# A change to a kernel

A Trainium2 kernel in raw Bass for eight cores. Each change is traced through the code before it is run; then its result is given, and at the end why.

## The inputs

From the reference program:

~~~python
kernel_name = 'mk_sandwich_d2_jaxref_r8_2bdd86'
~~~

The reference program's inputs, by name, type and shape, before any split over the cores:

~~~text
L0_attn_x: float32 [8, 512, 128]
L0_attn_Wq: float32 [128, 128]
L0_attn_gq: float32 [128]
L0_attn_bq: float32 [128]
L0_attn_Wk: float32 [128, 128]
L0_attn_gk: float32 [128]
L0_attn_bk: float32 [128]
L0_attn_Wv: float32 [128, 128]
L0_attn_gv: float32 [128]
L0_attn_bv: float32 [128]
L0_attn_Wp: float32 [128, 128]
L0_attn_bp: float32 [128]
L0_ffn_gate_w: float32 [16, 128]
L0_ffn_w1: float32 [16, 64, 128]
L0_ffn_w2: float32 [16, 128, 64]
L0_ffn_sfc1: float32 [256, 128]
L0_ffn_sfc2: float32 [256, 128]
L0_ffn_sfc3: float32 [128, 256]
L1_attn_W_Q: float32 [128, 128]
L1_attn_W_K: float32 [128, 128]
L1_attn_W_V: float32 [128, 128]
L1_attn_W_K_prime: float32 [128, 128]
L1_attn_W_O: float32 [128, 128]
L1_attn_alpha: float32 []
L1_ffn_wqkv: float32 [2, 128, 1536]
L1_ffn_q_scale: float32 [2, 64]
L1_ffn_k_scale: float32 [2, 64]
L1_ffn_wo: float32 [2, 512, 128]
L1_ffn_ln_g: float32 [2, 128]
L1_ffn_ln_b: float32 [2, 128]
L1_ffn_w1: float32 [2, 128, 682]
L1_ffn_b1: float32 [2, 682]
L1_ffn_w2: float32 [2, 341, 128]
L1_ffn_b2: float32 [2, 128]
~~~

## The kernel

This version passes the check below. Parts that the changes do not touch are left out, as marked.

~~~python
from contextlib import ExitStack
import numpy as np
import concourse.bass as bass
from concourse import mybir
ALU = mybir.AluOpType
ACT = mybir.ActivationFunctionType
AX = mybir.AxisListType
F32 = mybir.dt.float32
F32R = mybir.dt.float32r
BF16 = mybir.dt.bfloat16
U32 = mybir.dt.uint32
P = 128
B, N, D = 8, 512, 128
T = N // P
TILES = B * T
# ... lines 16 to 19 left out
NEG = -1e30
EXPERTS, HID_E, SHARED = 16, 64, 256
UNITS = SHARED // P + EXPERTS * HID_E // P
HEADS, HD = 16, 8
G = HEADS // 4
LAYERS, LH, LD = 2, 8, 64
INNER = LH * LD
PAIRS = LH // 2
BACK = 64
HID_F = 341
FF = [(0, 128), (128, 128), (256, HID_F - 256)]
def build(nc, x, wl0, gb, bp, gate, ew_a, ew_u, ew_d, wl1, alpha, wqkv, qks, wo, lngb, fw1, fb1, fw2, fb2,
          c_mat, c_sel, c_band, c_small, c_rot, out):
    ctx = ExitStack()
    with ctx:
        def sb(name, shape, dt=F32):
            return ctx.enter_context(nc.sbuf_tensor(name, shape, dt))
        def signal(name):
            return ctx.enter_context(nc.semaphore(name))
        ps = ctx.enter_context(nc.psum_tensor("ps", [P, 8, 512], F32))
        arena = ctx.enter_context(nc.sbuf_tensor("arena", [P, 8192], F32))
        arena2 = ctx.enter_context(nc.sbuf_tensor("arena2", [P, TILES * (D + 1)], F32))
        def part(start, *dims, arena=arena):
            names = "abcdef"[:len(dims)]
            size = int(np.prod(dims))
            flat = arena[:, start:start + size]
            if len(dims) == 1:
                return flat
            return flat.rearrange(f"p ({' '.join(names)}) -> p {' '.join(names)}", **dict(zip(names, dims)))
# ... lines 49 to 55 left out
        w1_in = part(3 * 4 * N + 1408, 3, D)
# ... lines 57 to 59 left out
        wqkv_sb = sb("wqkv_sb", [P, LAYERS, 3, INNER])
        qks_sb = sb("qks_sb", [P, LAYERS, 2, LD])
        wo_sb = sb("wo_sb", [P, LAYERS, PAIRS, D])
        lngb_sb = sb("lngb_sb", [P, LAYERS, 2])
        fw1_sb = sb("fw1_sb", [P, LAYERS, 2 * HID_F])
        fb1_sb = sb("fb1_sb", [P, LAYERS, 2, 3])
        fw2_sb = sb("fw2_sb", [P, LAYERS, 3, D])
        fb2_sb = sb("fb2_sb", [P, LAYERS, D])
        mats = sb("mats", [P, 4, P])
        ident, shift, carry, blocks = (mats[:, i, :] for i in range(4))
# ... lines 70 to 77 stand in the diff
        calm = sb("calm", [P, N], BF16)
        iota = small[:, 16:32]
        one_at_hd, zero = small[:, 48:80], small[:, 80:81]
        one = small[:, 17:18]
        q_low, k_low, kp_low, k_one, kp_one = (small[:, 32 + i:33 + i] for i in range(5))
        rot_in = part(3 * 4 * N + 384, 4, T, LD)
        rot = sb("rot", [P, LAYERS, 4, T, LD])
        x_rest = part(0, REST, D)
        xn_all = part(0, TILES, D + 1, arena=arena2)
# ... lines 87 to 91 left out
        wcov = part(0, 3, D)
# ... lines 93 to 95 left out
        sig = part(2048, 3, N, arena=arena2)
# ... lines 97 to 102 left out
        xT = sb("xT", [P, N])
        hT = sb("hT", [P, N])
# ... lines 105 to 122 left out
        disp_T = sb("disp_T", [3 * EXPERTS, N], BF16)
        act_h = sb("act_h", [P, 2, N])
        hid = sb("hid", [P, 2, N])
        cov = hid[:, 1, 0:D + 1]
        vv, vvw = hid[:, 0, 0:D], hid[:, 0, D:2 * D]
        rnd = sb("rnd", [P, 2, N], F32R)
        q_max = sb("q_max", [P, 2, N], F32R)
        q_exp = sb("q_exp", [P, 2, N], F32R)
        kk = sb("kk", [P, 2, 2, N], F32R)
        v_aug = sb("v_aug", [P, T, HEADS, 32])
        mx = sb("mx", [P, 2, T, P], F32R)
        prob = part(0, 3, 4, N)
        oT = sb("oT", [P, N])
# ... lines 136 to 138 left out
        sq = part(0, 2, INNER)
        ssq = sb("ssq", [P, 2, LH])
        rn = sb("rn", [P, T, 2, LH])
        ra = part(1024, LH, LD)
# ... lines 143 to 151 stand in the diff
        half_st = sb("half_st", [P, 2, 2, 6])
        l_mx = sb("l_mx", [P, LH])
        l_sc = sb("l_sc", [P, 2, LH])
# ... lines 155 to 162 stand in the diff
        s_w = {use: signal(f"s_w_{use}") for use in ("norm", "moe", "staged", "heads", "local")}
        c_moe = signal("c_moe")
        c_heads = signal("c_heads")
# ... lines 166 to 185 left out
        s_var = signal("s_var")
        s_rstd = signal("s_rstd")
        s_rows = signal("s_rows")
# ... lines 189 to 195 stand in the diff
        a_turned = signal("a_turned")
        a_cols = signal("a_cols")
        s_sig = signal("s_sig")
# ... lines 199 to 232 left out
        l_v = signal("l_v")
        l_ss = signal("l_ss")
        l_rnk = signal("l_rnk")
        l_rnq = signal("l_rnq")
        l_qprod = signal("l_qprod")
        l_qrow = signal("l_qrow")
        l_kread = signal("l_kread")
        l_krow = signal("l_krow")
        l_qps = signal("l_qps")
# ... lines 242 to 247 stand in the diff
        l_r = signal("l_r")
        l_pn = signal("l_pn")
        l_pps = signal("l_pps")
        l_pT_in = signal("l_pT_in")
        l_pv = signal("l_pv")
# ... lines 253 to 264 left out
        LOADS = {
            "norm": [(gb_sb[:], gb), (bp_sb[:], bp)],
            "moe": [(gate_sb[:], gate), (sel_f, c_sel), (wa_sb[:], ew_a), (wu_sb[:], ew_u), (wd_sb[:], ew_d)],
            "staged": [(band_f, c_band), (rot_in, c_rot), (qks_sb[:], qks), (w1_in, wl1[:, 0:3, :]),
# ... lines 269 to 284 left out
        ALL_FIVE = -(-2 * (EXPS - EXP_AFTER) // 3) * 3
        def exp_bank(m):
            return m % 3 if m < ALL_FIVE else (m - ALL_FIVE) % 5
# ... lines 288 to 304 stand in the diff
            return [(l, s - l * LAYER_SLOTS) for s in range(-LEAD, (LAYERS - 1) * LAYER_SLOTS + LAST)
                    for l in range(LAYERS) if -LEAD <= s - l * LAYER_SLOTS < LAST]
        HALF_DONE = (HALF_FF[0] + 3, HALF_FF[1] + 4)
# ... lines 308 to 315 stand in the diff
            if what:
                return 5 + 4 * l + (2 if l + 1 < LAYERS else 1) * h
            return 3 + h if l == 0 else 2 + 4 * l + 2 * h
# ... lines 319 to 323 left out
        def _(sp):
            def store_out():
                for h in range(2):
                    half = slice(2 * h, 2 * h + 2)
                    sp.wait_ge(s_final, h + 1)
                    sp.dma_start(out_rows[:, half, :], xc[:, half, :]).then_inc(s_out, 16)
            sp.dma_start(x_in[:, :, :], x[:, 0:T, :]).then_inc(p_own, 16)
            for c in range(CHUNKS):
                r = slice(c * CHUNK, (c + 1) * CHUNK)
                sp.dma_start(x_rest[:, r, :], x[:, T + c * CHUNK:T + (c + 1) * CHUNK, :]).then_inc(p_rest[c], 16)
# ... lines 334 to 339 stand in the diff
        def _(pool):
            pool.memset(calm[:, :], 0.0)
            pool.memset(xn_all[:, :, D:D + 1], 1.0)
# ... lines 343 to 346 left out
            for c in range(CHUNKS):
                r = slice(c * CHUNK, (c + 1) * CHUNK)
# ... lines 349 to 351 left out
                pool.tensor_tensor(r_nm[:, r], r_mv[:, r, 0], r_rs[:, r], ALU.mult)
                pool.drain()
                pool.tensor_scalar(r_nm[:, r], r_nm[:, r], -1.0, None, ALU.mult).then_inc(p_rstd, 1)
# ... lines 355 to 358 left out
            pool.tensor_copy(ident_bf[:, :], ident)
            pool.tensor_copy(sel[:, :, :], sel_f[:, :, :]).then_inc(c_moe, 1)
            for k in range(1, 3):
                pool.wait_ge(a_var, k)
# ... lines 363 to 369 stand in the diff
            pool.drain()
            pool.memset(hT[64:P, 0:1], 0.0)
            pool.drain().then_inc(s_zero, 1)
# ... lines 373 to 376 left out
            pool.tensor_scalar(alpha_sb[:, 1:2], alpha_sb[:, 0:1], -1.0, 1.0, ALU.mult, ALU.add)
            pool.drain().then_inc(c_heads, 1)
            def rstd(k, m=T):
                dst = ln_rs2 if k in (2, 4) else ln_rs
                pool.wait_ge(s_var, k)
                pool.tensor_tensor(dst[:, 0:m], ln_ve[:, 0:m], half_neg[:, 0:m], ALU.pow).then_inc(s_rstd, 1)
# ... lines 383 to 389 stand in the diff
            H = LD // 2
            for l in range(LAYERS):
                for i in range(2):
                    sc = qks_sb[:, l, i, :].unsqueeze(1).to_broadcast([P, T, LD])
                    pool.tensor_tensor(rot[:, l, 2 * i, :, :], rot_in[:, 2 * i, :, :], sc, ALU.mult)
                    for a in range(2):
                        pool.tensor_tensor(rot[:, l, 2 * i + 1, :, a * H:(a + 1) * H],
                                           rot_in[:, 2 * i + 1, :, a * H:(a + 1) * H],
                                           qks_sb[:, l, i, (1 - a) * H:(2 - a) * H].unsqueeze(1)
                                           .to_broadcast([P, T, H]), ALU.mult)
# ... lines 400 to 402 left out
            def inverse_norms(l, t, c):
                pool.wait_ge(l_ss, l * T + t + 1)
                pool.tensor_tensor(rn[:, t, c, :], ssq[:, c, :], half_neg[:, 0:LH], ALU.pow)\
                    .then_inc((l_rnq, l_rnk)[c], 1)
            def q_rows(l, t):
                i = l * T + t + 1
                pool.wait_ge(l_qprod, i)
# ... lines 410 to 426 stand in the diff
                t = tile_in(n, PROJECT + 3)
                if t is not None:
                    inverse_norms(l, t, 0)
                t = tile_in(n, PROJECT + 4)
                if t is not None:
                    q_rows(l, t)
                if n in HALF_START:
                    rstd(half_norm_no(l, HALF_START.index(n)), 2)
                if l == LAYERS - 1 and n in HALF_DONE:
                    rstd(half_norm_no(l, HALF_DONE.index(n)) + 1, 2)
        @block.scalar
        def _(act):
# ... lines 439 to 444 left out
            act.copy(xT[:, :], ps[:, 0, :]).then_inc(p_cols, 1)
            for c in range(CHUNKS - 1):
                act.wait_ge(p_rstd, c + 2)
                for t in range(c * CHUNK, (c + 1) * CHUNK):
                    act.activation(xn_all[:, T + t, 0:D], x_rest[:, t, :], ACT.Identity, bias=r_nm[:, t:t + 1],
                                   scale=r_rs[:, t:t + 1]).then_inc(p_rows, 1)
            act.wait_ge(p_gram, 1)
            act.activation(cov[:, :], ps[:, 4, 0:D + 1], ACT.Copy, scale=1.0 / (B * N)).then_inc(p_cov, 1)
            act.wait_ge(p_h, 3)
            act.wait_ge(n_aff, 1)
            for i in (2, 0, 1):
                act.activation(sig[:, i, :], ps[:, 1 + i, :], ACT.Sigmoid,
                               bias=bn[:, 3, i:i + 1], scale=bn[:, 2, i:i + 1]).then_inc(s_sig, 1)
            act.wait_ge(a_turned, 1)
            act.copy(v_rows.rearrange("p t d -> p (t d)"), ps[:, 3, :]).then_inc(a_cols, 1)
            act.wait_ge(s_vvwps, 1)
            act.copy(vvw[:, :], ps[:, 4, P:2 * P]).then_inc(s_vvw, 1)
            def columns(k, dst):
                act.wait_ge(s_turned, k)
                act.copy(dst, ps[:, 0, :]).then_inc(s_cols, 1)
            act.wait_ge(a_turned, 2)
            act.copy(xT[:, :], ps[:, 0, :]).then_inc(a_cols, 1)
            act.wait_ge(s_top, 1)
            act.activation(top_w[:, 0, :], top_d[:, :], ACT.Sigmoid, scale=-1.0)
            act.activation(top_w[:, 1, :], top_d[:, :], ACT.Sigmoid).then_inc(s_topw, 1)
            for n in range(UNITS):
                if n == 2:
                    act.wait_ge(s_dispps, 1)
                    act.copy(disp_T[:, :], ps[0:3 * EXPERTS, 5, :]).then_inc(s_dispT, 1)
# ... lines 474 to 478 left out
            def rounded(i):
# ... lines 480 to 482 left out
                act.activation(rnd[:, i % 2, :], ps[:, proj_bank(i), :], ACT.Identity,
                               bias=(0.0, k_one, kp_one)[KINDS[i % 3]]).then_inc(s_rnd, 1)
            def shifts(s):
                act.wait_ge(s_mps, s + 1)
                act.copy(q_exp[:, s % 2, :], ps[:, 7, :]).then_inc(s_shift, 1)
            def exps(e):
                w, jp = divmod(e, 2)
                if jp == 0 and w >= 3:
                    act.wait_ge(s_pv, 2 * (w - 2))
                for i in range(2):
                    m = 2 * e + i
                    act.wait_ge(s_sps, m + 1)
                    act.activation(prob[:, w % 3, 2 * jp + i, :], ps[:, exp_bank(m), :], ACT.Exp,
                                   scale=HD ** -0.5).then_inc(s_exp, 1)
# ... lines 497 to 500 left out
            act.copy(v_aug[:, :, :, 0:HD], ps[:, 7, :].rearrange("p (t h d) -> p t h d", t=T, d=HD))\
                .then_inc(s_vaug, 1)
            for k in range(BODIES):
                e, s, r = k - EXP_AFTER, k // STEP - 1, k % STEP
                if 0 <= e < EXPS:
                    exps(e)
# ... lines 507 to 510 left out
                if r == 4 and s >= 1:
                    act.wait_ge(s_pv, 8 * s)
                    if s >= 2:
# ... lines 514 to 520 stand in the diff
                act.wait_ge(s_turned, turn_no(l, 0, h))
                act.copy(hT[0:64, H2 * h:H2 * h + H2], ps[0:64, sum_bank[h], H2:N])
                w = H2 - h
                act.copy(hT[64:P, H2 * h + 1:H2 * h + 1 + w], ps[64:P, sum_bank[h], H2:H2 + w])\
                    .then_inc(s_cols, 1)
            def normed_columns(l, h):
                act.wait_ge(s_turned, turn_no(l, 1, h))
                act.activation(xT[:, H2 * h:H2 * h + H2], ps[:, sum_bank[h], 0:H2], ACT.Identity,
                               bias=lngb_sb[:, l, 1:2], scale=lngb_sb[:, l, 0:1]).then_inc(s_cols, 1)
            def gelu(l, h, c):
# ... lines 531 to 534 left out
                act.activation(act_h[0:m, i % 2, 0:H2], ps[0:m, up_bank[h] + c % 2, 0:H2], ACT.Gelu,
                               bias=fb1_sb[0:m, l, 1, c:c + 1]).then_inc(f_act, 1)
# ... lines 537 to 543 left out
            def values(l, t):
                i = l * T + t + 1
                act.wait_ge(l_qkv, 3 * i)
# ... lines 547 to 583 stand in the diff
                if t is not None:
                    turned_q(l, t)
# ... lines 586 to 598 stand in the diff
                    columns_late(l, 1)
                t = tile_in(n, PROJECT)
                if t is not None:
                    squares(l, t)
                t = tile_in(n, PROJECT + 1)
                if t is not None:
                    values(l, t)
                for h, m in ((0, n - HALF_FF[0]), (1, n - HALF_FF[1])):
                    if m == 0:
                        normed_columns(l, h)
                    if m == (1, 2)[h]:
                        gelu(l, h, 0)
# ... lines 611 to 617 stand in the diff
        @block.vector
        def _(dve):
            H = LD // 2
            def moments(src, var):
# ... lines 622 to 627 left out
                dve.tensor_scalar(ln_ve[:, :], ln_mv[:, :, 1], EPS, None, ALU.add).then_inc(var, 1)
            def normed(src, dst, rows=None):
                for t in range(T):
                    tile = dve.tensor_scalar(dst[:, t, :], src[:, t, :], ln_mv[:, t, 0:1], ln_rs2[:, t:t + 1],
                                             ALU.subtract, ALU.mult)
# ... lines 633 to 635 left out
            def residual_norm(k, src, x_old, shifted, x_new, dst, var, rstd, rows):
                moments(src, var)
                for t in range(T):
                    dve.scalar_tensor_tensor(shifted[:, t, :], src[:, t, :], ln_mv[:, t, 0:1], x_old[:, t, :],
                                             ALU.subtract, ALU.mult, accum_out=ln_cov[:, t:t + 1])
                dve.drain()
                dve.tensor_scalar(ln_cov[:, :], ln_cov[:, :], 2.0 / D, None, ALU.mult)
                dve.drain()
                dve.wait_ge(rstd, k)
                dve.scalar_tensor_tensor(ln_ve[:, :], ln_rs[:, :], -EPS, ln_cov[:, :], ALU.mult, ALU.add)
                dve.drain()
                dve.tensor_tensor(ln_ve[:, :], ln_ve[:, :], ln_rs[:, :], ALU.mult)
                dve.drain()
                dve.tensor_tensor(ln_ve[:, :], ln_ve[:, :], x_vk[:, :], ALU.add).then_inc(var, 1)
                for t in range(T):
                    dve.scalar_tensor_tensor(shifted[:, t, :], src[:, t, :], ln_rs[:, t:t + 1], x_old[:, t, :],
                                             ALU.mult, ALU.add)
                dve.tensor_tensor(ln_nm[:, :], ln_mv[:, :, 0], ln_rs[:, :], ALU.mult)
                dve.drain()
                dve.tensor_tensor(ln_mv[:, :, 0], ln_nm[:, :], x_mu[:, :], ALU.add)
# ... lines 656 to 660 left out
                dve.tensor_scalar(x_vk[:, :], ln_ve[:, :], 1.0, None, ALU.add)
# ... lines 662 to 667 left out
            def rest_stats(c):
# ... lines 669 to 676 left out
                dve.tensor_scalar(r_ve[:, r], r_mv[:, r, 1], EPS, None, ALU.add).then_inc(p_var, 1)
            dve.wait_ge(p_rstd, 1)
            for t in range(T):
                dve.tensor_scalar(xn_all[:, t, 0:D], x_in[:, t, :], ln_mv[:, t, 0:1], ln_rs[:, t:t + 1],
                                  ALU.subtract, ALU.mult).then_inc(p_rows, 1)
# ... lines 682 to 684 left out
            for t in range((CHUNKS - 1) * CHUNK, REST):
                dve.tensor_scalar(xn_all[:, T + t, 0:D], x_rest[:, t, :], r_rs[:, t:t + 1], r_nm[:, t:t + 1],
                                  ALU.mult, ALU.add).then_inc(p_last, 1)
# ... lines 688 to 690 left out
            dve.tensor_tensor(wcov[:, :, :], ps[:, 5, 0:3 * D].rearrange("p (i d) -> p i d", i=3), w0[:, 0:3, :],
                              ALU.mult).then_inc(p_prod, 1)
# ... lines 693 to 699 left out
            dve.tensor_scalar(bn[:, 0, :], bn[:, 0, :], 0.0, EPS, ALU.max, ALU.add).then_inc(n_var, 1)
# ... lines 701 to 707 left out
            dve.tensor_tensor(vv[:, :], ps[:, 4, 0:P], blocks, ALU.mult).then_inc(s_vv, 1)
            dve.wait_ge(s_sig, 3)
            dve.tensor_tensor(sig[:, 0, :], sig[:, 0, :], sig[:, 1, :], ALU.mult).then_inc(s_qk, 1)
# ... lines 711 to 758 left out
            def parts(i):
# ... lines 760 to 766 left out
                dve.scalar_tensor_tensor(dst, rnd[:, i % 2, :], (q_low, k_low, kp_low)[kind],
                                         ps[:, proj_bank(i), :], ALU.mult, ALU.add).then_inc(s_part, 1)
            def maxima(n):
# ... lines 770 to 774 left out
                dve.tensor_reduce(mx[:, s % 2, qt, c:c + 1], ps[:, 3 + n % 3, :], AX.X, ALU.max,
                                  negate=True).then_inc(s_amax, 1)
            def output(s):
# ... lines 778 to 786 left out
                if a == 1:
                    first, second = (o_nrm[:, i, :, :].rearrange("p (t j) d -> p t (j d)", t=T) for i in range(2))
# ... lines 789 to 804 left out
            def half_moments(l, h):
# ... lines 806 to 813 left out
                dve.tensor_scalar(ln_ve[:, 0:2], ln_mv[:, 0:2, 1], EPS, None, ALU.add).then_inc(s_var, 1)
# ... lines 815 to 823 left out
            def hidden(l, h, c):
# ... lines 825 to 828 left out
                dve.scalar_tensor_tensor(hid[0:m, i % 2, 0:H2], ps[0:m, up_bank[h] + c % 2, H2:N],
                                         fb1_sb[0:m, l, 0, c:c + 1], act_h[0:m, i % 2, 0:H2],
                                         ALU.add, ALU.mult).then_inc(f_hid, 1)
            def ff_rows(l, h):
                src, dst = (v[:, 2 * h:2 * h + 2, :] for v in (rows_of[l], rows_of[l + 1]))
                dve.tensor_tensor(dst, src, fb2_sb[:, l, :].unsqueeze(1).to_broadcast([P, 2, D]), ALU.add)
                dve.drain()
                dve.wait_ge(f_down, chunk_no(l, h, 2) + 1)
                dve.tensor_tensor(dst, dst, ps[:, sum_bank[h], 0:H2].rearrange("p (t d) -> p t d", t=2), ALU.add)
                if l + 1 < LAYERS:
# ... lines 839 to 841 left out
            def sums(l, t):
                i = l * T + t + 1
                dve.wait_ge(l_sq, 2 * i)
                if i >= 2:
                    dve.wait_ge(l_rnq, i - 1)
                dve.tensor_reduce(ssq[:, :, :], sq[:, :, :].rearrange("p i (h d) -> p i h d", d=LD), AX.X, ALU.add)
                dve.drain()
                dve.tensor_scalar(ssq[:, :, :], ssq[:, :, :], 1e-24, None, ALU.max).then_inc(l_ss, 1)
            def rotated(l, t, c):
# ... lines 851 to 854 left out
                pa, pb = (rq[:, i, :].rearrange("p (h d) -> p h d", d=LD) for i in range(2)) if c == 0 else (ra, rb)
                src = ps[:, c, :].rearrange("p (h d) -> p h d", d=LD)
                cos = rot[:, l, 2 * c, t, :].unsqueeze(1).to_broadcast([P, LH, LD])
                dve.tensor_tensor(pa, src, cos, ALU.mult)
                for a in range(2):
                    sin = rot[:, l, 2 * c + 1, t, a * H:(a + 1) * H].unsqueeze(1).to_broadcast([P, LH, H])
                    last = dve.tensor_tensor(pb[:, :, a * H:(a + 1) * H], src[:, :, (1 - a) * H:(2 - a) * H], sin,
                                             ALU.mult)
                if c == 0:
                    last.then_inc(l_qprod, 1)
                else:
                    dve.drain()
                    dve.tensor_tensor(ra[:, :, :], ra[:, :, :], rb[:, :, :], ALU.add).then_inc(l_kread, 1)
            def scaled_k(l, t):
                i = l * T + t + 1
                dve.wait_ge(l_rnk, i)
                if i >= 2:
                    dve.wait_ge(l_kps, i - 1)
# ... lines 873 to 892 stand in the diff
                    dve.bn_stats(ln_st[:, i, :], y[:, 2 * h + i, :])
                dve.drain()
# ... lines 895 to 897 left out
                dve.tensor_scalar(ln_ve[:, 0:2], ln_mv[:, 0:2, 1], EPS, None, ALU.add).then_inc(s_var, 1)
            def last_added(h):
                half = slice(2 * h, 2 * h + 2)
                dve.wait_ge(s_rstd, half_norm_no(LAYERS - 1, h) + 1)
                for i in range(2):
                    dve.tensor_scalar(xn[:, 2 * h + i, :], y[:, 2 * h + i, :], ln_mv[:, i, 0:1],
                                      ln_rs[:, i:i + 1], ALU.subtract, ALU.mult)
                dve.drain()
                dve.tensor_tensor(xc[:, half, :], xc[:, half, :], xn[:, half, :], ALU.add).then_inc(s_final, 1)
            def output_added(l, t):
                dve.wait_ge(l_wo, l * T + t + 1)
                dve.tensor_tensor(rows_of[l][:, t, :], rows_of[l][:, t, :], ps[:, wo_bank(t), 0:D], ALU.add)\
                    .then_inc(l_res, 1)
# ... lines 911 to 920 stand in the diff
                t = tile_in(n, PROJECT + 1)
                if t is not None:
                    rotated(l, t, 1)
                t = tile_in(n, PROJECT + 2)
                if t is not None:
                    sums(l, t)
                t = tile_in(n, PROJECT + 3)
                if t is not None:
                    rotated(l, t, 0)
                t = tile_in(n, PROJECT + 4)
                if t is not None:
                    scaled_k(l, t)
                if n in HALF_START:
                    dve.drain()
                    half_moments(l, HALF_START.index(n))
                if n - 1 in HALF_START:
                    half_normed(l, HALF_START.index(n - 1))
# ... lines 938 to 945 left out
                if l == LAYERS - 1:
# ... lines 947 to 951 left out
        def _(pe):
            def turn(src, dst, rows=None, count=0):
                for t in range(T):
                    if rows:
                        pe.wait_ge(rows, count + (t + 1))
                    last = pe.transpose(dst[:, t * P:(t + 1) * P], src[:, t, :], ident)
                return last
            def stir(bank, times):
                for _ in range(times):
                    pe.matmul(ps[:, bank, :], calm[:, 0:P], calm[:, :], start=True, stop=True)
# ... lines 962 to 1099 left out
            def weigh(w, h):
# ... lines 1101 to 1105 left out
                for j in range(4):
                    last = pe.matmul(ps[32 * j:32 * j + 32, 6, half], v_aug[:, kt, 4 * (s // 2) + j, :],
                                     prob[:, w % 3, j, half], start=(kt == 0 and h == 0), stop=(kt == T - 1),
                                     skip_group_check=True)
# ... lines 1110 to 1161 left out
            def turn_half(l, what, h):
                k = turn_no(l, what, h)
                src = (rows_of[l], xn)[what]
                for i in range(2):
                    pe.wait_ge(s_rows, tiles_before(k) + i + 1)
                    o = H2 * (1 - what) + P * i
                    last = pe.transpose(ps[:, sum_bank[h], o:o + P], src[:, 2 * h + i, :], ident)
                last.then_inc(s_turned, 1)
            def project(l, t, c):
                i = l * T + t + 1
                if i >= 2:
                    pe.wait_ge((l_qprod, l_kread, l_v)[c], i - 1)
                pe.matmul(ps[:, c, :], hT[:, t * P:(t + 1) * P], wqkv_sb[:, l, c, :],
                          start=True, stop=True).then_inc(l_qkv, 1)
            def turn_q_or_k(l, t, c):
# ... lines 1177 to 1232 stand in the diff
                if t == 0:
                    pe.wait_ge(l_kread, l * T + T)
                elif wo_bank(t) == wo_bank(t - 1):
                    pe.wait_ge(l_res, l * T + t)
                for a in range(PAIRS):
                    last = pe.matmul(ps[:, wo_bank(t), 0:D], l_oT[:, a, :], wo_sb[:, l, a, :],
                                     start=(a == 0), stop=(a == PAIRS - 1))
                last.then_inc(l_wo, 1)
# ... lines 1241 to 1262 left out
            def ff_down(l, h, c):
                i, m = chunk_no(l, h, c), FF[c][1]
                pe.wait_ge(f_hid, i + 1)
                for t in range(2):
                    last = pe.matmul(ps[:, sum_bank[h], t * P:(t + 1) * P], hid[0:m, i % 2, t * P:(t + 1) * P],
                                     fw2_sb[0:m, l, c, :], start=(c == 0 and t == 0), stop=(c == 2),
                                     skip_group_check=True)
                last.then_inc(f_down, 1)
# ... lines 1271 to 1290 stand in the diff
                if n == -LEAD:
                    turn_half(l, 0, 0)
                if n == LATE:
                    turn_half(l, 0, 1)
                t = tile_in(n, PROJECT - 1)
                if t is not None:
                    pe.wait_ge(s_cols, turn_no(l, 0, t // 2))
                    project(l, t, 1)
                t = tile_in(n, PROJECT)
                if t is not None:
                    project(l, t, 0)
                t = tile_in(n, PROJECT + 1)
                if t is not None:
# ... lines 1304 to 1306 left out
                if n in HALF_START:
                    shift_upper(l, HALF_START.index(n))
                    if l == LAYERS - 1 and n == HALF_START[1]:
                        stir(5, 8)
                for h, m in ((0, n - HALF_FF[0]), (1, n - HALF_FF[1])):
                    if m == 0:
                        turn_half(l, 1, h)
                        if l == LAYERS - 1 and h == 1:
# ... lines 1315 to 1324 left out
def rotary_tables():
    half = np.arange(0, LD, 2, dtype=np.float32)
    inv_freq = (np.float32(1.0) / np.float32(10000.0) ** (half / np.float32(LD))).astype(np.float32)
    t = np.arange(N, dtype=np.float32)
    freqs = (t[:, None] * inv_freq[None, :]).astype(np.float32)
    freqs = np.concatenate([freqs, freqs], axis=-1)
    base = (half + np.float32(0.4 * LD)) / np.float32(1.4 * LD)
    power = (t - N // 2) / np.float32(32.0)
    scale = base[None, :] ** power[:, None]
    scale = np.concatenate([scale, scale], axis=-1)
    sign = np.where(np.arange(LD) < LD // 2, -1.0, 1.0).astype(np.float32)
    cos, sin = np.cos(freqs), np.sin(freqs) * sign
    tables = np.stack([cos * scale, sin * scale, cos / scale, sin / scale])
    return tables.astype(np.float32).reshape(4, T, P, LD).transpose(2, 0, 1, 3)
def constants():
    mats = np.zeros((P, 4, P), np.float32)
    mats[:, 0] = np.eye(P)
    mats[:, 1] = np.eye(P, k=1)
    mats[P - 1, 2, 0] = 1.0
    mats[:, 3] = np.kron(np.eye(HEADS), np.ones((HD, HD))) * HD ** -0.5
# ... lines 1345 to 1352 stand in the diff
    small[:, 16:32] = np.arange(16)
    r = np.arange(P) % 32
    small[:, 32] = np.where((r >= 16) & (r < 24), -1.0, 0.0)
    for i in range(2):
        small[:, 33 + i] = np.where((r >= 8) & (r < 16), -1.0, 0.0) + (r == 24 + i)
        small[:, 35 + i] = r == 24 + i
    return [mats, sel, band.astype(np.float32), small, rotary_tables()]
def kernel(**inputs):
    import concourse.bacc as bacc
    from concourse.bass_utils import run_bass_kernel_spmd
    i = {k: np.asarray(v) for k, v in inputs.items()}
    L0, F0, L1, F1 = "L0_attn_", "L0_ffn_", "L1_attn_", "L1_ffn_"
    def cat(parts, axis=1):
        return np.concatenate(parts, axis=axis)
    def rows(v, shape):
        return np.broadcast_to(v, shape)
    fb1 = np.zeros((LAYERS, 2, 3 * P), np.float32)
    fb1[:, :, 0:HID_F] = i[F1 + "b1"].reshape(LAYERS, 2, HID_F)
    fw2 = np.zeros((LAYERS, 3 * P, D), np.float32)
    fw2[:, 0:HID_F] = i[F1 + "w2"]
    arrays = {
        "wl0": np.stack([i[L0 + w].T for w in ("Wq", "Wk", "Wv", "Wp")], axis=1),
        "gb": np.stack([i[L0 + w] for w in ("gq", "bq", "gk", "bk", "gv", "bv")], axis=1),
# ... lines 1376 to 1381 left out
        "wl1": np.stack([i[L1 + w].T for w in ("W_Q", "W_K", "W_K_prime", "W_V", "W_O")], axis=1),
        "alpha": rows(i[L1 + "alpha"].reshape(1, 1), (P, 1)),
        "wqkv": i[F1 + "wqkv"].reshape(LAYERS, D, 3, INNER).transpose(1, 0, 2, 3),
        "qks": rows(np.stack([i[F1 + "q_scale"], i[F1 + "k_scale"]], axis=1)[None], (P, LAYERS, 2, LD)),
        "wo": i[F1 + "wo"].reshape(LAYERS, PAIRS, P, D).transpose(2, 0, 1, 3),
        "lngb": np.stack([i[F1 + "ln_g"], i[F1 + "ln_b"]], axis=1).transpose(2, 0, 1),
        "fw1": i[F1 + "w1"].transpose(1, 0, 2),
        "fb1": fb1.reshape(LAYERS, 2, 3, P).transpose(3, 0, 1, 2),
        "fw2": fw2.reshape(LAYERS, 3, P, D).transpose(2, 0, 1, 3),
        "fb2": rows(i[F1 + "b2"][None], (P, LAYERS, D)),
# ... lines 1392 to 1394 left out
    arrays = {k: np.ascontiguousarray(a) for k, a in arrays.items()}
    tiles = i[L0 + "x"].reshape(B, T, P, D)
    cores = []
    for c in range(B):
        mine_first = tiles[[c] + [b for b in range(B) if b != c]].reshape(TILES, P, D)
        cores.append({"x": np.ascontiguousarray(mine_first.transpose(1, 0, 2)), **arrays})
# ... lines 1401 to 1407 left out
~~~

## The check

Each version is built for the chip and then run in the instruction-level simulator with its race detector on. The run must end, and the outputs must be finite and agree with the reference within bounds. A version can fail by a data race, a semaphore race, a deadlock, NaN or inf, wrong values, a read of memory that it has not written, or a refusal by the build. The simulator fills memory that was never written with NaN and refuses most reads of bytes that still belong to an earlier tile.

## Change 1, to the kernel above

~~~diff
--- before.py
+++ after.py
@@ -70,8 +70,8 @@
         ident_bf = sb("ident_bf", [P, P], BF16)
         sel_f = part(REST * D, 8, P)[0:3 * EXPERTS]
         sel = sb("sel", [3 * EXPERTS, 8, P], BF16)
-        band_f = part(3 * 4 * N, 2, BACK + P)
-        band = sb("band", [P, 2, BACK + P], BF16)
+        band_f = part(3 * 4 * N, 2, P)
+        band = sb("band", [P, 2, P], BF16)
         small = sb("small", [P, 81])
         half_neg = small[:, 0:16]
         ident_r = sb("ident_r", [P, P], F32R)
@@ -143,9 +143,10 @@
         rb = part(1536, LH, LD)
         qk_rows = part(2048, 2, INNER)
         v_rows = part(3072, T, D)
-        q_bd = part(0, LH, N, arena=arena2)
+        qT = part(0, 2, PAIRS, P, arena=arena2)
+        v_mix = part(1024, T, INNER, arena=arena2)
         rq = wa_sb[:, 0:2 * INNER // P, :].rearrange("p (i a) c -> p i (a c)", i=2)
-        kT = part(3072, PAIRS, N)
+        kT = sb("kT", [P, PAIRS, (T + 1) * P])
         v_loc = part(5120, T, INNER)
         rows_of = (y, o_rows, y)
         scratch = sb("scratch", [P, 1])
@@ -155,8 +156,8 @@
         l_nb = sb("l_nb", [P, LH])
         l_sum = sb("l_sum", [P, LH])
         l_rec = sb("l_rec", [P, LH])
-        l_p = sb("l_p", [P, LH, 2 * P])
-        l_pT = part(7168, 2, 2, 2, P)
+        l_p = sb("l_p", [P, LH, P])
+        l_pT = part(3072, 2, PAIRS, P, arena=arena2)
         l_oT = oT[:, :].rearrange("p (a n) -> p a n", a=PAIRS)
         s_small = signal("s_small")
         s_w0 = signal("s_w0")
@@ -189,7 +190,6 @@
         s_turned = signal("s_turned")
         s_cols = signal("s_cols")
         s_vone = signal("s_vone")
-        s_qzero = signal("s_qzero")
         a_var = signal("a_var")
         a_rstd = signal("a_rstd")
         a_rows = signal("a_rows")
@@ -242,6 +242,7 @@
         l_kps = signal("l_kps")
         l_qT = signal("l_qT")
         l_kT = signal("l_kT")
+        l_mix = [signal(f"l_mix{t}") for t in range(T)]
         l_s = signal("l_s")
         l_max = signal("l_max")
         l_exp = signal("l_exp")
@@ -288,17 +289,17 @@
         KINDS = (1, 0, 2)
         def proj_bank(i):
             return i if i < 2 else 7
-        ALL_PAIRS = T * PAIRS
-        LAG = 2
-        PROJECT = -2 * PAIRS + 2 - LAG
+        TILE = 4
+        PROJECT = -2 * TILE
         TURN = PROJECT + 5
-        OUTPUT = PAIRS + LAG + 1
-        HALF_START = (2 * PAIRS + LAG + 2, 4 * PAIRS + LAG + 2)
+        PROBS = 2
+        WEIGH = TILE
+        OUTPUT = TILE + 2
+        HALF_START = (2 * TILE + 3, 4 * TILE + 3)
         HALF_FF = (HALF_START[0] + 2, HALF_START[1] + 2)
         LEAD, LATE = 1 - PROJECT, -3
         LAST = HALF_FF[1] + 6
-        LAYER_SLOTS = 29
-        FIRST_PROBS = {max(0, PAIRS * t + TURN + 1 - LAG): t for t in range(T)}
+        LAYER_SLOTS = 28
         H2 = N // 2
         sum_bank, up_bank = (0, 7), (1, 3)
         def timetable():
@@ -308,8 +309,10 @@
         def half_norm_no(l, h):
             return 5 + 2 * l + (h if l + 1 < LAYERS else 2 * h)
         def tile_in(n, first):
-            t, r = divmod(n - first, PAIRS)
+            t, r = divmod(n - first, TILE)
             return t if r == 0 and 0 <= t < T else None
+        def half_no(l, t, e):
+            return 2 * (l * T + t) + e + 1
         def wo_bank(t):
             return 1 if t < 2 else 7
         def turn_no(l, what, h):
@@ -334,6 +337,12 @@
             for use, loads in LOADS.items():
                 for dst, src in loads:
                     sp.dma_start(dst, src).then_inc(s_w[use], 16)
+            for l in range(LAYERS):
+                for t in range(T):
+                    sp.wait_ge(l_v, l * T + t + 1)
+                    sp.dma_start(v_mix[0:64, t, :], v_loc[0:64, t, :]).then_inc(l_mix[t], 16)
+                    if t + 1 < T:
+                        sp.dma_start(v_mix[64:P, t + 1, :], v_loc[64:P, t, :]).then_inc(l_mix[t + 1], 16)
             store_out()
             sp.wait_ge(s_out, 32)
         @block.gpsimd
@@ -363,7 +372,6 @@
                 pool.tensor_tensor((ln_rs, ln_rs2)[k - 1][:, :], ln_ve[:, :], half_neg[:, 0:T], ALU.pow).then_inc(a_rstd, 1)
             pool.wait_ge(s_w["staged"], LOADED["staged"])
             pool.wait_ge(s_disp, 1)
-            pool.memset(l_p[:, :, :], 0.0)
             pool.memset(mx[:, :, :, :].bitcast(F32), 0.0)
             pool.tensor_copy(ident_r[:, :], ident)
             pool.memset(waug[:, :, :, :, :, :], 0.0)
@@ -383,7 +391,8 @@
             pool.tensor_tensor(v_aug[:, :, :, :].rearrange("p t h c -> p (t h) c"),
                                one_at_hd.unsqueeze(1).to_broadcast([P, T * HEADS, 32]),
                                zero.unsqueeze(2).to_broadcast([P, T * HEADS, 32]), ALU.add).then_inc(s_vone, 1)
-            pool.memset(q_bd[:, :, :], 0.0).then_inc(s_qzero, 1)
+            pool.memset(kT[:, :, 64:P], 0.0)
+            pool.memset(v_mix[:, 0, :], 0.0)
             rstd(1)
             rstd(2)
             pool.tensor_copy(band[:, :, :], band_f[:, :, :])
@@ -410,17 +419,16 @@
                 if i >= 2:
                     pool.wait_ge(l_qps, i - 1)
                 pool.tensor_tensor(qk_rows[:, 0, :], rq[:, 0, :], rq[:, 1, :], ALU.add).then_inc(l_qrow, 1)
-            def norm_probs(l, n):
-                t, a = divmod(n, PAIRS)
-                lo = P if t == 0 else BACK
-                r = slice(2 * a, 2 * a + 2)
-                pool.wait_ge(l_r, l * ALL_PAIRS + n + 1)
-                pool.tensor_tensor(l_p[:, r, lo:2 * P], l_p[:, r, lo:2 * P],
-                                   l_rec[:, r].unsqueeze(2).to_broadcast([P, 2, 2 * P - lo]), ALU.mult)\
+            def norm_probs(l, t, e):
+                pool.wait_ge(l_r, half_no(l, t, e))
+                pool.tensor_tensor(l_p[:, e:LH:2, :], l_p[:, e:LH:2, :],
+                                   l_rec[:, e:LH:2].unsqueeze(2).to_broadcast([P, PAIRS, P]), ALU.mult)\
                     .then_inc(l_pn, 1)
             for l, n in timetable():
-                if 0 <= n - 1 < ALL_PAIRS:
-                    norm_probs(l, n - 1)
+                for e in range(2):
+                    t = tile_in(n, 1 + e)
+                    if t is not None:
+                        norm_probs(l, t, e)
                 t = tile_in(n, PROJECT + 2)
                 if t is not None:
                     inverse_norms(l, t, 1)
@@ -514,7 +522,6 @@
                         act.wait_ge(s_ops, s - 1)
                     act.copy(oT[:, :], ps[:, 6, :]).then_inc(s_oT, 1)
             columns(2, xT[:, :])
-            act.wait_ge(s_qzero, 1)
             act.wait_ge(s_zero, 1)
             act.wait_ge(s_w["local"], LOADED["local"])
             def columns_late(l, h):
@@ -547,37 +554,28 @@
                 act.copy(v_loc[:, t, :], ps[:, 2, :]).then_inc(l_v, 1)
             def turned_k(l, t):
                 act.wait_ge(l_kps, l * T + t + 1)
-                act.copy(kT[:, :, t * P:(t + 1) * P], ps[:, 5, :].rearrange("p (a n) -> p a n", a=PAIRS))\
+                windows = kT[:, :, t * P:(t + 2) * P].rearrange("p a (b c) -> p a b c", c=64)
+                act.copy(windows[:, :, 0:4:3, :], ps[:, 5, :].rearrange("p (a w c) -> p a w c", a=PAIRS, c=64))\
                     .then_inc(l_kT, 1)
             def turned_q(l, t):
                 act.wait_ge(l_qps, l * T + t + 1)
-                for e in range(2):
-                    r = slice(64 * e, 64 * e + 64)
-                    last = act.copy(q_bd[r, e:LH:2, t * P:(t + 1) * P],
-                                    ps[r, 6, :].rearrange("p (a n) -> p a n", a=PAIRS))
-                last.then_inc(l_qT, 1)
-            def turned_probs(l, n):
-                k = l * ALL_PAIRS + n + 1
-                act.wait_ge(l_pps, k)
-                if n >= 2:
-                    act.wait_ge(l_pv, k - 2)
-                act.copy(l_pT[:, n % 2, :, :, :].rearrange("p e k n -> p (e k n)"), ps[:, 5 + n % 2, :])\
-                    .then_inc(l_pT_in, 1)
-            def exps(l, n):
-                t, a = divmod(n, PAIRS)
-                k = l * ALL_PAIRS + n + 1
-                lo = P if t == 0 else BACK
-                act.wait_ge(l_max, k)
+                act.copy(qT[:, t % 2, :, :].rearrange("p a n -> p (a n)"), ps[:, 6, :]).then_inc(l_qT, 1)
+            def turned_probs(l, t, e):
+                act.wait_ge(l_pps, half_no(l, t, e))
                 if t >= 1:
-                    act.wait_ge(l_pps, k - PAIRS)
-                for h in (2 * a, 2 * a + 1):
-                    o = (BACK + P) * (h % 2)
-                    last = act.activation(l_p[:, h, lo:2 * P], ps[:, 3 + a % 2, o + lo - BACK:o + BACK + P],
-                                          ACT.Exp, bias=l_nb[:, h:h + 1], scale=l_sc[:, t % 2, h:h + 1],
-                                          accum_out=l_sum[:, h:h + 1])
+                    act.wait_ge(l_pv, l * T + t)
+                act.copy(l_pT[:, e, :, :].rearrange("p a n -> p (a n)"), ps[:, 5 + e, :]).then_inc(l_pT_in, 1)
+            def exps(l, t, e):
+                act.wait_ge(l_max, half_no(l, t, e))
+                if t >= 1:
+                    act.wait_ge(l_pps, half_no(l, t - 1, e))
+                for a in range(PAIRS):
+                    h = 2 * a + e
+                    last = act.activation(l_p[:, h, :], ps[:, 3 + e, a * P:(a + 1) * P], ACT.Exp,
+                                          bias=l_nb[:, h:h + 1], scale=l_sc[:, t % 2, h:h + 1])
                 last.then_inc(l_exp, 1)
             def heads_out(l, t):
-                act.wait_ge(l_pv, l * ALL_PAIRS + PAIRS * (t + 1))
+                act.wait_ge(l_pv, l * T + t + 1)
                 act.copy(l_oT[:, :, :].rearrange("p a n -> p (a n)"), ps[:, 7, :]).then_inc(l_o, 1)
             for l, n in timetable():
                 t = tile_in(n, TURN + 1)
@@ -586,13 +584,17 @@
                 t = tile_in(n, OUTPUT - 1)
                 if t is not None:
                     heads_out(l, t)
-                if 0 <= n - LAG < ALL_PAIRS:
-                    turned_probs(l, n - LAG)
+                for e in range(2):
+                    t = tile_in(n, PROBS + e)
+                    if t is not None:
+                        turned_probs(l, t, e)
                 t = tile_in(n, TURN)
                 if t is not None:
                     turned_k(l, t)
-                if 0 <= n < ALL_PAIRS:
-                    exps(l, n)
+                t = tile_in(n, 0)
+                if t is not None:
+                    exps(l, t, 0)
+                    exps(l, t, 1)
                 if n == -LEAD:
                     columns_late(l, 0)
                 if n == LATE:
@@ -611,7 +613,7 @@
                         gelu(l, h, 1)
                     if m == (2, 3)[h]:
                         gelu(l, h, 2)
-                if n == ALL_PAIRS - 1:
+                if n == TILE * (T - 1):
                     act.activation(scratch[:, :], zero, ACT.Gelu)
                 if n == HALF_FF[1] + 3 and l + 1 < LAYERS:
                     act.activation(scratch[:, :], zero, ACT.Exp)
@@ -873,20 +875,21 @@
                 dve.tensor_tensor(qk_rows[:, 1, :].rearrange("p (h d) -> p h d", d=LD), ra[:, :, :],
                                   rn[:, t, 1, :].unsqueeze(2).to_broadcast([P, LH, LD]), ALU.mult)\
                     .then_inc(l_krow, 1)
-            def local_max(l, n):
-                t, a = divmod(n, PAIRS)
-                r = slice(2 * a, 2 * a + 2)
-                if a == 0:
-                    dve.wait_ge(l_rnq, l * T + t + 1)
-                    dve.tensor_scalar(l_sc[:, t % 2, :], rn[:, t, 0, :], 8.0, None, ALU.mult)
-                dve.wait_ge(l_s, l * ALL_PAIRS + n + 1)
-                s2 = ps[:, 3 + a % 2, 0:2 * (BACK + P)].rearrange("p (e c) -> p e c", e=2)
-                dve.tensor_reduce(l_mx[:, r], s2[:, :, BACK if t == 0 else 0:], AX.X, ALU.max, negate=True)
+            def local_scale(l, t):
+                dve.wait_ge(l_rnq, l * T + t + 1)
+                dve.tensor_scalar(l_sc[:, t % 2, :], rn[:, t, 0, :], 8.0, None, ALU.mult)
+            def local_max(l, t, e):
+                r = slice(e, LH, 2)
+                dve.wait_ge(l_s, half_no(l, t, e))
+                dve.tensor_reduce(l_mx[:, r], ps[:, 3 + e, :].rearrange("p (a c) -> p a c", a=PAIRS), AX.X, ALU.max,
+                                  negate=True)
                 dve.drain()
                 dve.tensor_tensor(l_nb[:, r], l_mx[:, r], l_sc[:, t % 2, r], ALU.mult).then_inc(l_max, 1)
-            def reciprocals(l, n):
-                r = slice(2 * (n % PAIRS), 2 * (n % PAIRS) + 2)
-                dve.wait_ge(l_exp, l * ALL_PAIRS + n + 1)
+            def reciprocals(l, t, e):
+                r = slice(e, LH, 2)
+                dve.wait_ge(l_exp, half_no(l, t, e))
+                dve.tensor_reduce(l_sum[:, r], l_p[:, r, :], AX.X, ALU.add)
+                dve.drain()
                 dve.reciprocal(l_rec[:, r], l_sum[:, r]).then_inc(l_r, 1)
             def last_moments(h):
                 for i in range(2):
@@ -911,10 +914,15 @@
             dve.wait_ge(c_local, 1)
             dve.wait_ge(s_w["local"], LOADED["local"])
             for l, n in timetable():
-                if 0 <= n < ALL_PAIRS:
-                    local_max(l, n)
-                if 0 <= n - 1 < ALL_PAIRS:
-                    reciprocals(l, n - 1)
+                t = tile_in(n, 0)
+                if t is not None:
+                    local_scale(l, t)
+                    local_max(l, t, 0)
+                    local_max(l, t, 1)
+                for e in range(2):
+                    t = tile_in(n, 1 + e)
+                    if t is not None:
+                        reciprocals(l, t, e)
                 t = tile_in(n, OUTPUT)
                 if t is not None:
                     output_added(l, t)
@@ -1177,56 +1185,48 @@
                 i = l * T + t + 1
                 rows, turned = ((l_qrow, l_qps), (l_krow, l_kps))[c]
                 pe.wait_ge(rows, i)
-                before = PAIRS * t + TURN + 1 - LAG
-                if c == 0 and before >= 1:
-                    pe.wait_ge(l_pT_in, l * ALL_PAIRS + before)
                 for a in range(PAIRS):
                     last = pe.transpose(ps[:, 6 - c, a * P:(a + 1) * P], qk_rows[:, c, a * P:(a + 1) * P], ident)
                 last.then_inc(turned, 1)
-            def local_scores(l, n):
-                t, a = divmod(n, PAIRS)
-                if a == 0:
-                    pe.wait_ge(l_qT, l * T + t + 1)
-                    pe.wait_ge(l_kT, l * T + t + 1)
-                if n >= 2:
-                    pe.wait_ge(l_exp, l * ALL_PAIRS + n - 1)
-                lo = BACK if t == 0 else 0
-                bank = 3 + a % 2
+            def local_scores(l, t):
+                if l or t:
+                    pe.wait_ge(l_exp, 2 * (l * T + t))
+                masked = band[:, 0 if t else 1, :].unsqueeze(1).to_broadcast([P, PAIRS, P])
                 for e in range(2):
-                    o = (BACK + P) * e
-                    pe.matmul(ps[:, bank, o + lo:o + BACK + P], q_bd[:, 2 * a + e, t * P:(t + 1) * P],
-                              kT[:, a, t * P - BACK + lo:(t + 1) * P], start=(e == 0), stop=False,
-                              skip_group_check=True)
-                both = ps[:, bank, 0:2 * (BACK + P)].rearrange("p (e c) -> p e c", e=2)
-                pe.matmul(both[:, :, lo:], ident_bf[:, :], band[:, :, lo:], start=False, stop=True,
-                          skip_group_check=True).then_inc(l_s, 1)
-            def turn_probs(l, n):
-                t, a = divmod(n, PAIRS)
-                k = l * ALL_PAIRS + n + 1
-                pe.wait_ge(l_pn, k)
-                if n in FIRST_PROBS:
-                    pe.wait_ge(l_kT, l * T + FIRST_PROBS[n] + 1)
-                elif n - 1 in FIRST_PROBS:
-                    pe.wait_ge(l_qT, l * T + FIRST_PROBS[n - 1] + 1)
-                elif n >= 2:
-                    pe.wait_ge(l_pT_in, k - 2)
-                for e in range(2):
-                    for k in range(0 if t else 1, 2):
-                        o = (2 * e + k) * P
-                        last = pe.transpose(ps[:, 5 + a % 2, o:o + P], l_p[:, 2 * a + e, k * P:(k + 1) * P], ident)
+                    pe.matmul(ps[:, 3 + e, :].rearrange("p (a c) -> p a c", a=PAIRS), ident_bf[:, :], masked,
+                              start=True, stop=False, skip_group_check=True)
+                pe.wait_ge(l_qT, l * T + t + 1)
+                pe.wait_ge(l_kT, l * T + t + 1)
+                windows = kT[:, :, t * P:(t + 2) * P].rearrange("p a (b c) -> p a b c", c=64)
+                for a in range(PAIRS):
+                    for w in range(2):
+                        for e in range(2):
+                            d, q = slice(64 * e, 64 * e + 64), slice(64 * w, 64 * w + 64)
+                            last = pe.matmul(ps[q, 3 + e, a * P:(a + 1) * P].rearrange("p (b c) -> p b c", c=64),
+                                             qT[d, t % 2, a, q], windows[d, a, 0:2, :] if w == 0 else windows[d, a, 0:4:3, :],
+                                             start=False, stop=(a == PAIRS - 1), skip_group_check=True)
+                            if a == PAIRS - 1 and w == 1:
+                                last.then_inc(l_s, 1)
+            def turn_probs(l, t, e):
+                pe.wait_ge(l_pn, half_no(l, t, e))
+                if t + 1 < T:
+                    pe.wait_ge((l_kT, l_qT)[e], l * T + t + 2)
+                for a in range(PAIRS):
+                    last = pe.transpose(ps[:, 5 + e, a * P:(a + 1) * P], l_p[:, 2 * a + e, :], ident)
                 last.then_inc(l_pps, 1)
-            def local_weigh(l, n):
-                t, a = divmod(n, PAIRS)
-                pe.wait_ge(l_pT_in, l * ALL_PAIRS + n + 1)
-                if a == 0 and t >= 1:
+            def local_weigh(l, t):
+                pe.wait_ge(l_pT_in, half_no(l, t, 1))
+                pe.wait_ge(l_mix[t], 16 * (2 if t else 1) * (l + 1))
+                if t >= 1:
                     pe.wait_ge(l_o if wo_bank(t - 1) != 7 else l_res, l * T + t)
-                for e in range(2):
-                    h = 2 * a + e
-                    for k in range(0 if t else 1, 2):
-                        last = pe.matmul(ps[64 * e:64 * e + 64, 7, a * P:(a + 1) * P],
-                                         v_loc[:, t - 1 + k, h * LD:(h + 1) * LD], l_pT[:, a % 2, e, k, :],
-                                         start=(a == 0 and k == (0 if t else 1)), stop=(k == 1),
-                                         skip_group_check=True)
+                for a in range(PAIRS):
+                    for w in range(2):
+                        for e in range(2):
+                            h, q = 2 * a + e, slice(64 * w, 64 * w + 64)
+                            last = pe.matmul(ps[64 * e:64 * e + 64, 7, a * P + 64 * w:a * P + 64 * w + 64],
+                                             (v_mix, v_loc)[w][:, t, h * LD:(h + 1) * LD], l_pT[:, e, a, q],
+                                             start=(a == 0 and w == 0), stop=(a == PAIRS - 1 and w == 1),
+                                             skip_group_check=True)
                 last.then_inc(l_pv, 1)
             def output_rows(l, t):
                 pe.wait_ge(l_o, l * T + t + 1)
@@ -1271,20 +1271,22 @@
             pe.wait_ge(c_local, 1)
             pe.wait_ge(s_w["local"], LOADED["local"])
             for l, n in timetable():
-                if 0 <= n < ALL_PAIRS:
-                    local_scores(l, n)
-                out_tile = tile_in(n, OUTPUT)
-                if out_tile is None and 0 <= n - LAG - 1 < ALL_PAIRS:
-                    local_weigh(l, n - LAG - 1)
+                t = tile_in(n, 0)
+                if t is not None:
+                    local_scores(l, t)
+                t = tile_in(n, WEIGH)
+                if t is not None:
+                    local_weigh(l, t)
                 t = tile_in(n, TURN + 1)
                 if t is not None:
                     turn_q_or_k(l, t, 0)
-                if 0 <= n - LAG < ALL_PAIRS:
-                    turn_probs(l, n - LAG)
-                if out_tile is not None:
-                    output_rows(l, out_tile)
-                    if n - LAG - 1 < ALL_PAIRS:
-                        local_weigh(l, n - LAG - 1)
+                for e in range(2):
+                    t = tile_in(n, PROBS + e)
+                    if t is not None:
+                        turn_probs(l, t, e)
+                t = tile_in(n, OUTPUT)
+                if t is not None:
+                    output_rows(l, t)
                 t = tile_in(n, TURN)
                 if t is not None:
                     turn_q_or_k(l, t, 1)
@@ -1345,8 +1347,12 @@
     sel = np.zeros((3 * EXPERTS, 8, P), np.float32)
     for e in range(EXPERTS):
         sel[e::EXPERTS, e // 2, HID_E * (e % 2):HID_E * (e % 2) + HID_E] = 1.0
-    q, c = np.arange(P)[:, None], np.arange(BACK + P)[None, :]
-    band = np.repeat(np.where((q <= c) & (c <= q + BACK), 0.0, NEG)[:, None, :], 2, axis=1)
+    q, c = np.arange(BACK)[:, None], np.arange(BACK)[None, :]
+    own, back = c <= q, c >= q
+    later = np.concatenate([back, own], axis=1)
+    seen = np.stack([np.concatenate([np.concatenate([own, back & some], axis=1), later], axis=0)
+                     for some in (True, False)], axis=1)
+    band = np.where(seen, 0.0, NEG)
     small = np.zeros((P, 81), np.float32)
     small[:, 48 + HD] = 1.0
     small[:, 0:16] = -0.5
~~~

### Trace

1. Hunks in order.
 - `band_f`/`band` shrink from `2, BACK + P` to `2, P`.
 - `q_bd` is replaced by `qT` (arena2 0..1024) and `v_mix` (arena2 1024..3072). `kT` becomes its own buffer of (T+1)*P columns. `l_p` is halved, and `l_pT` goes to arena2 3072..4096.
 - `s_qzero` goes; `l_mix[0..3]` come.
 - Schedule constants change: TILE=4, PROJECT=-8, TURN=-3, PROBS=2, WEIGH=4, OUTPUT=6, HALF_START=(11,19), HALF_FF=(13,21), LAST=27, LAYER_SLOTS=28. `half_no` is added.
 - SP: DMAs from `v_loc` to `v_mix`.
 - Pool: memsets of `kT[:, :, 64:P]` and `v_mix[:, 0, :]`, and `norm_probs` by tile and parity.
 - ACT: `turned_k`, `turned_q`, `turned_probs`, `exps`, `heads_out`.
 - DVE: `local_scale`, `local_max`, `reciprocals`.
 - PE: `local_scores` in banks 3+e, `turn_probs` in banks 5+e, `local_weigh` in bank 7, new slot order.
 - Host: `band` is now built from 64-wide blocks.

2. Space. arena2 holds 32*129 = 4128 floats; the new views end at 4096, so they fit. SBUF growth per partition is kT 4*5*128*4 = 10240, less 4096 for `l_p`, less 256 for `band`: 5888 bytes. The total cannot be formed, because many allocations are left out.

3. Key layout. `windows[:, :, 0:4:3, :]` takes blocks 0 and 3 of a 256-column window. Tile t's first half lands at t*128..+64 and its second half at (t+1)*128+64..+128. Block 64..128 of kT is never written by ACT; the pool memset supplies it. Queries with w=0 read blocks 0:2, which are own first half then previous second half; w=1 reads blocks 0 and 3, both own. For t=3 the window ends at 640 = 5*128, in bounds.

4. Mask. Is it the old band? Old: q <= c <= q+64 with key = c-64, that is q-64 <= key <= q. First-half row: own c<=q, previous second half c-64 >= q-64, i.e. `back`. Second-half row: first half c >= q (`back`), then `own`. `later = [back, own]` and `[own, back & some]` match the column order of step 3. The stack on axis 1 gives [128,2,128]; index 1 (some=False) serves t=0 by `band[:, 0 if t else 1, :]`. Every row keeps its diagonal, so the maximum is finite and masked entries become exp of a huge negative, 0.

5. Values. For w=0 the stationary is `v_mix`: partitions 0:64 are v_loc tile t, and 64:128 are tile t-1's upper half, in the same key order. For t=0 the upper half is zero from the memset, and DMAs to tile 0 name only 0:64 in both layers. Nothing unwritten is read.

6. Ordering of the two memsets, now without `s_qzero`. PE and DVE hold `pe.wait_ge(c_local, 1)` and its DVE twin before the timetable. The line that raises c_local is left out; printed Pool order puts both memsets before rstd(1), rstd(2) and the band copy that PE needs. The DMA waits `l_v`, raised after ACT sees `l_qkv` from PE, which waited c_local. On these lines no access is left loose.

7. Semaphores on the DMAs. l_mix[0] gets 16 per layer, the others 32; the wait `16 * (2 if t else 1) * (l + 1)` is the whole sum. Two DMAs share l_mix[t]; the DMA page of the Trainium skill warns that a partial count proves nothing, but here the wait needs every increment issued so far. Could layer 1's increments fill layer 0's count? Layer 1's `l_v` needs PE `project` at layer-0 slot 19 or later, after weigh(3) at slot 16 on PE. Matmuls complete in program order per the TensorE page, so the layer-0 reads of `v_mix` are over as well.

8. Overwriting `v_loc` in layer 1 while a layer-0 DMA reads it: those DMAs' l_mix counts were waited on by PE at slots up to 16, before layer 1's l_qkv. v_loc[64:P, 3] has no DMA.

9. Banks 5 and 6, where waits were removed from `turn_q_or_k`. turn_k(1) at slot 1 follows turn_k(0), whose reader is covered by the l_kT wait in scores(0). turn_probs(0,0) at slot 2 waits l_kT >= 2. turn_q(1), also slot 2, follows scores(0)'s l_qT wait. turn_probs(0,1) at slot 3 waits l_qT >= 2. Weigh(0) at slot 4 waits l_pT_in >= 2, covering turn_k(2) at slot 5 and turn_q(2) at slot 6. For t=3 there is no turn wait; turn_probs(3,e) at slots 14 and 15 follow weigh(2) at 12, which waited l_pT_in 6. All covered.

10. Banks 3 and 4. Scores(t) wait l_exp 2(lT+t), so both exps of the previous tile are finished, and they follow l_max. In layer 1 bank 3 was the feed-forward bank of half 1; PE's `f_hid` waits in `ff_down` cover its DVE reads and, through f_act, ACT's. Row tiles e=0 and e=1 write different banks; the PSUM page reports a collision when different row tiles of one tiling mode write one bank × quadrant at the same time. The w pair are column tiles. One start=True matmul over all 512 columns sets bits on all partitions, so start=False adds.

11. Bank 7 in weigh: start only at a=0, w=0, separately for each 64-partition e. Later columns find cleared bits and overwrite, each written once. Re-use waits l_o for t=1,2 and l_res 3 for t=3; output_rows(2) at slot 14 waits l_o 3. No overlap.

12. `l_p`, `l_rec`, `l_nb`, `l_pT`: exps(t,e) waits l_pps of t-1, behind l_pn and l_r, so the DVE sum and pool product are finished. `turned_probs` waits l_pv lT+t. l_pv now rises once per tile, and heads_out waits lT+t+1. local_scale's write is separated from its use by `dve.drain()`. `reciprocals` drains between sum and reciprocal.

13. Deadlock? PE slot 0 needs l_qT 1 and l_kT 1 (ACT slots -2, -3). PE slot 2 needs l_pn 1 (Pool slot 1, from DVE slot 1, from ACT slot 0) and l_kT 2 (ACT slot 1). ACT slot 2 does turned_q(1) before turned_probs(0,0), while PE does turn_q(1) before turn_probs: same order. DVE slot 0 ends with scaled_k(1), feeding PE turn_k(1) at slot 1. SP waits l_v, ascending. Slot 12 is a middle repeat, and slot 18, output_rows(3), precedes HALF_START 19. No cycle.

14. Feed-forward timing: LAYER_SLOTS, HALF_START, HALF_FF, OUTPUT and LAST all fall by one, while PROJECT, TURN and LEAD stay, so layer 1's early slots keep their distance to layer 0's feed-forward.

15. Weighing. No fault is found. The riskiest new access is PE's read of `v_mix`, closed by `pe.wait_ge(l_mix[t], 16 * (2 if t else 1) * (l + 1))`. What remains is the unseen c_local line and the unsummed space. The forecast is a pass.

Verdict before the run: it passes the check (chance of passing: 83 in 100).

### Result

The version passed the check. It also gave the right result on a Trainium2 chip.

## Why change 1 passed

A near version failed with a data race:

~~~text
RaceCondition: Serialization hazard (Pool instruction with Q7 core 4 writing SBUF partitions 64-79 then Pool instruction with Q7 core 0 writing SBUF partitions 64-79): the earlier instruction is Pool instruction #41 and engine Pool is only synchronized with Pool instructions through #39 when the current instruction issues; two Q7 cores both reading, or both writing, the same 16 SBUF partitions at the same time can corrupt data and hang the Pool engine (seen on trn2 hardware). Make the Pool engine wait for the earlier instruction's completion before it issues the current one.
Earlier instruction:
[cut]
~~~

From that version to this one:

~~~diff
--- before.py
+++ after.py
@@ -393,5 +393,5 @@
                                zero.unsqueeze(2).to_broadcast([P, T * HEADS, 32]), ALU.add).then_inc(s_vone, 1)
             pool.memset(kT[:, :, 64:P], 0.0)
-            pool.memset(v_mix[64:P, 0, :], 0.0)
+            pool.memset(v_mix[:, 0, :], 0.0)
             rstd(1)
             rstd(2)
~~~

The easiest place to break was the pair of adjacent Pool memsets, `pool.memset(kT[:, :, 64:P], 0.0)` and `pool.memset(v_mix[:, 0, :], 0.0)`. No wait or drain is printed between them. The GPSIMD page says that consecutive Pool instructions are no barrier between Q7 cores. The settled rule is that cores are counted from the operand's start partition.

Both operands start at partition 0, so core 4 writes partitions 64-79 in both instructions and each core follows itself.

The near version wrote `v_mix[64:P, 0, :]`. Starting at 64, its core 0 writes 64-79 while core 4 may still be writing them for the earlier memset. The message reports exactly cores 4 and 0 on partitions 64-79, with Pool synchronized only through #39 and the earlier instruction #41. Its listing is cut, but the count fits the printed order: after `pool.drain().then_inc(c_heads, 1)` come the `v_aug` add, the `kT` memset and the `v_mix` memset, which are #40, #41 and #42 if that drain is the synchronization through #39. The bytes differ; the rule concerns the same 16 partitions.

Only the upper half of tile 0 needs the zeros. Clearing the lower half too is harmless, because `sp.dma_start(v_mix[0:64, t, :], v_loc[0:64, t, :])` fills it later. The older memset `pool.memset(hT[64:P, 0:1], 0.0)` also starts at 64, but has a `pool.drain()` on each side.

The trace in hindsight. The forecast was right. Step 10 is incomplete: it names only bank 3 for the feed-forward of half 1, while `up_bank[h] + c % 2` also puts chunk 1 in bank 4, where the same `f_hid` waits apply. No single step decided it: steps 3 to 13 closed the masks, values, counts and banks, but the core map was never tested. Step 6 took up the two memsets and looked only at their later readers and the DMA; it closed them without comparing start partitions between neighbouring Pool instructions. Step 15 therefore named the `l_mix` wait as the riskiest access, while the near version broke at the memset.

Step 6 rested on the left-out line that raises `c_local`, step 10 partly on a left-out `f_act` wait, and step 2 left the space total open. The passing build settles the space; the passing run shows no fault at the two unseen lines.

To carry over. When a Pool memset or other Pool compute instruction is added next to another without a wait or drain between them, compare their start partitions: where their partition ranges overlap, different starts can put different Q7 cores on the same 16 partitions, even where the bytes are disjoint.
